# A change to a kernel

A Trainium2 kernel in raw Bass. Each change is traced through the code before it is run; then its result is given, and at the end why.

## The inputs

From the reference program:

~~~python
kernel_name = 'mk_cond_resid_d2_seqx_r4_1578d0'
~~~

The reference program's inputs, by name, type and shape:

~~~text
x: float32 [8, 256, 1024]
condB_coeff: float32 [8]
itok_B_0_23: int32 [8]
mask_Bx4096x4096_ik1: int32 [8, 1024, 1024]
L0_cond_W: float32 [1024, 1024]
L0_cond_b: float32 [1024]
L1_cond_W: float32 [1024, 1024]
L1_cond_b: float32 [1024]
L1_cond_lora_As: float32 [32, 1024, 16]
L1_cond_lora_Bs: float32 [32, 16, 1024]
~~~

## The kernel

This version passes the check below.

~~~python
from contextlib import ExitStack
import concourse.bass as bass
from concourse import mybir
ALU = mybir.AluOpType
ACT = mybir.ActivationFunctionType
F32 = mybir.dt.float32
F32R = mybir.dt.float32r
I32 = mybir.dt.int32
P = 128
BANK = 512
RING = 4
SCALING = 2.0
def cond_residual_two_layers(nc, x, coeff, slot_ids, mask, w0, b0, w1, b1, lora_a, lora_b, out):
    NB, T, D = x.shape
    SLOTS, _, R = lora_a.shape
    KT = D // P
    ST = T // P
    NH = D // BANK
    PAIR = BANK // T
    XG = KT // PAIR
    NG = 3
    EDGES = (0, 352, 696, R + D)
    WG = 2 * KT
    W1C = 2 * NH
    LR = 4 * R
    KS = LR + 2
    assert PAIR == 2 and ST == 2 and NH == 2 and XG == 4 and LR == 64
    with ExitStack() as ctx:
        def sb(name, shape, dt):
            return ctx.enter_context(nc.sbuf_tensor(name, shape, dt))
        def sem(name):
            return ctx.enter_context(nc.semaphore(name))
        ident = sb("ident", [P, P], F32)
        coeff_all = sb("coeff_all", [P, NB], F32)
        coeff_pairs = sb("coeff_pairs", [P, NB, 2], F32)
        coeff_now = sb("coeff_now", [P, 2], F32)
        ids = sb("ids", [1, NB], I32)
        b0_rows = sb("b0_rows", [KT, P], F32)
        b0_cols = sb("b0_cols", [P, KT], F32)
        w_stage = sb("w_stage", [P, 2, 2 * D], F32)
        w0_t = sb("w0_t", [P, KT, D], F32)
        w1_hi = sb("w1_hi", [P, KT, R + D], F32R)
        w1_lo = sb("w1_lo", [P, KT, R + D], F32R)
        masks = sb("masks", [P, RING, D], I32)
        sums = masks[:].bitcast(F32)
        wc_hi = sb("wc_hi", [P, RING, D], F32R)
        wc_lo = sb("wc_lo", [P, RING, D], F32R)
        x_rows = sb("x_rows", [P, ST, D], F32)
        x_hi = sb("x_hi", [P, KT, T], F32R)
        x_lo = sb("x_lo", [P, KT, T], F32R)
        y_hi = sb("y_hi", [P, KT, T], F32R)
        y_lo = sb("y_lo", [P, KT, T], F32R)
        a_raw = sb("a_raw", [P, KT, R], F32)
        b_raw = sb("b_raw", [P, D], F32)
        b_stack = sb("b_stack", [P, D], F32R)
        h_rows = sb("h_rows", [P, ST, KS], F32R)
        h_stack = sb("h_stack", [KS, T], F32R)
        z_rows = sb("z_rows", [P, ST, D], F32)
        y_ps = [ctx.enter_context(nc.psum_tensor(f"y_ps{j}", [P, BANK], F32)) for j in range(XG)]
        z_ps = [ctx.enter_context(nc.psum_tensor(f"z_ps{j}", [P, BANK], F32)) for j in range(NG)]
        t_ps = ctx.enter_context(nc.psum_tensor("t_ps", [P, BANK], F32))
        consts_in = sem("consts_in")
        ids_in = sem("ids_in")
        b1_in = sem("b1_in")
        x_part_in = [sem(f"x_part_in{g}") for g in range(XG)]
        x_in = sem("x_in")
        w0_in = [sem(f"w0_in{k}") for k in range(KT)]
        w1_in = [sem(f"w1_in{c}") for c in range(W1C)]
        mask_in = [sem(f"mask_in{j}") for j in range(RING)]
        lora_in = sem("lora_in")
        z_out = [sem(f"z_out{s}") for s in range(ST)]
        ident_zero = sem("ident_zero")
        ident_done = sem("ident_done")
        pairs_done = sem("pairs_done")
        b1_done = sem("b1_done")
        ones_done = sem("ones_done")
        diag_done = sem("diag_done")
        lora_hi_done = sem("lora_hi_done")
        lora_lo_done = sem("lora_lo_done")
        b0_ps = sem("b0_ps")
        b0_done = sem("b0_done")
        wt_ps = sem("wt_ps")
        w0_left = sem("w0_left")
        w0_right = sem("w0_right")
        w1_hi_done = sem("w1_hi_done")
        w1_lo_done = sem("w1_lo_done")
        xt_ps = sem("xt_ps")
        x_hi_done = sem("x_hi_done")
        x_lo_done = sem("x_lo_done")
        coeff_set = sem("coeff_set")
        signed_done = sem("signed_done")
        sum_done = sem("sum_done")
        wc_hi_done = sem("wc_hi_done")
        wc_lo_done = sem("wc_lo_done")
        block_used = sem("block_used")
        y_full = sem("y_full")
        y_hi_done = sem("y_hi_done")
        y_lo_done = sem("y_lo_done")
        h_full = sem("h_full")
        h_hi_done = sem("h_hi_done")
        h_lo_done = sem("h_lo_done")
        ht_ps = sem("ht_ps")
        h_stacked = sem("h_stacked")
        z_full = sem("z_full")
        z_done = sem("z_done")
        x_v = x.rearrange("b (s p) d -> b p s d", p=P)
        mask_v = mask.rearrange("b (k p) o -> b k p o", p=P)
        out_v = out.rearrange("b (s p) n -> b s p n", p=P)
        w0_v = w0.rearrange("(a p) (q c) -> q p a c", p=P, c=P)
        w1_v = w1.rearrange("(h a p) (q c) -> h q p a c", p=P, h=NH, c=BANK)
        la_v = lora_a.rearrange("s (k p) r -> s p k r", p=P)
        stages = [w_stage[:, 0], w_stage[:, 1], z_rows[:].rearrange("p s n -> p (s n)")]
        w0_blocks = [stages[k // 2 % 3][:, k % 2 * D:(k % 2 + 1) * D].rearrange("p (a c) -> p a c", c=P)
                     for k in range(KT)]
        w1_chunks = [stages[(c + 1) % 3].rearrange("p (a c) -> p a c", c=BANK) for c in range(W1C)]
        def need(eng, s, n):
            if not (isinstance(n, int) and n <= 0):
                eng.wait_ge(s, n)
        def weight_bank(j):
            if j < WG:
                return z_ps[j % 2]
            return (z_ps + [t_ps])[j % 4] if j < WG + KT else y_ps[j % 4]
        def x_bank(b, g):
            if isinstance(b, int) and b == 0:
                return (t_ps, z_ps[2])[g % 2]
            return (t_ps, z_ps[2], t_ps, y_ps[3])[g]
        def block_read(eng, b, k):
            if k < 0:
                b, k = b - 1, k + KT
            if isinstance(b, int) and b < 0:
                return
            if k == KT - 1:
                eng.wait_ge(y_full, XG * b + XG)
            else:
                eng.wait_ge(block_used, (KT - 1) * b + k + 1)
        block = ctx.enter_context(nc.Block())
        @block.sync
        def _(sp):
            def load_x(b):
                need(sp, xt_ps, XG * b)
                sp.dma_start(x_rows[:], x_v[bass.ds(b, 1)].rearrange("a p s d -> (a p) s d")).then_inc(x_in, 16)
            def load_mask(b, k):
                need(sp, wc_lo_done, KT * b + k - RING + 1)
                sp.dma_start(masks[:, k % RING, :],
                             mask_v[bass.ds(b, 1), k].rearrange("a p o -> (a p) o")).then_inc(mask_in[k % RING], 16)
            def load_w0(k):
                need(sp, wt_ps, 2 * (k // 2 * 2 - 4))
                sp.dma_start(w0_blocks[k], w0_v[k]).then_inc(w0_in[k], 16)
            def load_w1(c):
                sp.wait_ge(wt_ps, 4 * (c + 2))
                sp.dma_start(w1_chunks[c], w1_v[c // 2, c % 2]).then_inc(w1_in[c], 16)
            def load_lora(b):
                slot = sp.value_load(ids[0:1, bass.ds(b, 1)], min_val=0, max_val=SLOTS - 1)
                need(sp, lora_lo_done, 2 * b)
                sp.dma_start(a_raw[:], la_v[bass.ds(slot, 1)].rearrange("a p k r -> (a p) k r")).then_inc(lora_in, 16)
                for j in range(4):
                    sp.dma_start(b_raw[j * R:(j + 1) * R, :],
                                 lora_b[bass.ds(slot, 1)].rearrange("a r o -> (a r) o")).then_inc(lora_in, 16)
            XC = D // XG
            for g in range(XG):
                sp.dma_start(x_rows[:, :, g * XC:(g + 1) * XC],
                             x_v[0][:, :, g * XC:(g + 1) * XC]).then_inc(x_part_in[g], 16)
                load_w0(g)
                load_mask(0, g)
            load_w0(4)
            load_mask(0, 4)
            load_w0(5)
            load_w0(6)
            sp.wait_ge(ids_in, 16)
            load_lora(0)
            load_mask(0, 5)
            load_w0(7)
            load_w1(0)
            load_mask(0, 6)
            load_mask(0, 7)
            load_w1(1)
            load_mask(1, 0)
            load_x(1)
            load_w1(2)
            load_mask(1, 1)
            load_w1(3)
            for k in range(2, KT):
                load_mask(1, k)
            with sp.Fori(1, NB - 1) as b:
                load_lora(b)
                load_x(b + 1)
                for k in range(KT):
                    load_mask(b + 1, k)
            load_lora(NB - 1)
        @block.gpsimd
        def _(pool):
            pool.memset(ident[:], 0.0).then_inc(ident_zero, 1)
            pool.wait_ge(ident_zero, 1)
            pool.affine_select(out=ident[:], in_=ident[:], compare_op=ALU.not_equal, fill=1.0, base=0,
                               pattern=[[-1, P]], channel_multiplier=1).then_inc(ident_done, 1)
            pool.wait_ge(consts_in, 32)
            pool.tensor_scalar(coeff_pairs[:, :, 0], coeff_all[:], 2.0, None, ALU.mult).then_inc(pairs_done, 1)
            pool.tensor_scalar(coeff_pairs[:, :, 1], coeff_all[:], -1.0, None, ALU.mult).then_inc(pairs_done, 1)
            pool.wait_ge(ident_done, 1)
            for k in range(KT):
                pool.wait_ge(w0_in[k], 16)
                blk = w0_blocks[k][:, k, :]
                pool.tensor_tensor(blk, blk, ident[:], ALU.add).then_inc(diag_done, 1)
            pool.wait_ge(diag_done, KT)
            pool.wait_ge(b1_in, 32)
            pool.tensor_copy(b_stack[LR:KS, :], b_raw[LR:KS, :]).then_inc(b1_done, 1)
            pool.wait_ge(b1_done, 1)
            pool.tensor_tensor(b_stack[LR:KS, :], b_raw[LR:KS, :], b_stack[LR:KS, :].bitcast(F32),
                               ALU.subtract).then_inc(b1_done, 1)
            pool.wait_ge(b1_done, 2)
            pool.tensor_copy(b_stack[LR:LR + 1, :], b_raw[LR:LR + 1, :]).then_inc(b1_done, 1)
            pool.wait_ge(b1_done, 3)
            def raise_w1(c):
                pool.wait_ge(w1_in[c], 16)
                for n in range(4):
                    blk = w1_chunks[c][:, n, n * P:(n + 1) * P]
                    pool.tensor_tensor(blk, blk, ident[:], ALU.add).then_inc(diag_done, 1)
            def lora_low(b):
                pool.wait_ge(lora_hi_done, 2 * (b + 1))
                pool.tensor_tensor(w1_lo[:, :, 0:R], a_raw[:], w1_hi[:, :, 0:R].bitcast(F32),
                                   ALU.subtract).then_inc(lora_lo_done, 1)
                pool.wait_ge(lora_lo_done, 2 * b + 1)
                pool.tensor_tensor(b_stack[2 * R:LR, :], b_raw[2 * R:LR, :],
                                   b_stack[2 * R:LR, :].bitcast(F32), ALU.subtract).then_inc(lora_lo_done, 1)
            raise_w1(0)
            lora_low(0)
            pool.wait_ge(lora_lo_done, 2)
            raise_w1(3)
            pool.wait_ge(diag_done, KT + 8)
            with pool.Fori(1, NB) as b:
                lora_low(b)
        @block.tensor
        def _(pe):
            def weight_group(j):
                if j < WG:
                    k, h = divmod(j, 2)
                    src = [w0_blocks[k][:, 4 * h + n, :] for n in range(4)]
                    if h == 0:
                        pe.wait_ge(w0_in[k], 16)
                        pe.wait_ge(diag_done, k + 1)
                else:
                    c, g = divmod(j - WG, 4)
                    src = [w1_chunks[c][:, n, g * P:(g + 1) * P] for n in range(4)]
                    if g == 0:
                        pe.wait_ge(w1_in[c], 16)
                        pe.wait_ge(diag_done, KT + (4, 4, 4, 8)[c])
                bank = weight_bank(j)
                if j < WG + 2:
                    need(pe, (w0_left, w0_right)[j % 2], j // 2)
                elif j < WG + 4:
                    pe.wait_ge(x_lo_done, XG)
                elif WG + KT <= j < WG + KT + 4:
                    pe.wait_ge(y_lo_done, PAIR * (j - WG - KT + 1))
                else:
                    pe.wait_ge(w1_lo_done, j - WG - 3)
                for n in range(4):
                    ins = pe.transpose(bank[:, n * P:(n + 1) * P], src[n], ident[:])
                ins.then_inc(wt_ps, 1)
            def x_group(b, g, first=False):
                if isinstance(b, int) and b == 0:
                    pe.wait_ge(x_part_in[g], 16)
                elif g == 0:
                    pe.wait_ge(x_in, 16 * b)
                if first:
                    if b == 0:
                        need(pe, x_lo_done, g - 1)
                    else:
                        pe.wait_ge(w1_lo_done, (8, 7, 8, 16)[g])
                if g == 1 and not (first and b == 0):
                    need(pe, z_done, NG * ST * (b - 1))
                if g == 2 and not (first and b == 0):
                    pe.wait_ge(x_lo_done, XG * b + 1)
                bank = x_bank(b, g)
                for n in range(PAIR):
                    for s in range(ST):
                        ins = pe.transpose(bank[:, n * T + s * P:n * T + (s + 1) * P],
                                           x_rows[:, s, (PAIR * g + n) * P:(PAIR * g + n + 1) * P], ident[:])
                ins.then_inc(xt_ps, 1)
            def layer0_block(b, k):
                if isinstance(b, int) and b == 0 and k % PAIR == 0:
                    pe.wait_ge(x_lo_done, k // PAIR + 1)
                elif k == 0:
                    pe.wait_ge(x_lo_done, XG * (b + 1))
                if k == 0:
                    need(pe, y_lo_done, KT * b)
                pe.wait_ge(wc_lo_done, KT * b + k + 1)
                for o in range(KT):
                    acc = y_ps[o // PAIR][:, (o % PAIR) * T:(o % PAIR + 1) * T]
                    for n, (w, xs) in enumerate(((wc_hi, x_hi), (wc_hi, x_lo), (wc_lo, x_hi))):
                        ins = pe.matmul(acc, w[:, k % RING, o * P:(o + 1) * P], xs[:, k, :],
                                        start=(k == 0 and o % PAIR == 0 and n == 0),
                                        stop=(k == KT - 1 and n == 2), skip_group_check=True)
                    if k == KT - 1 and o % PAIR == PAIR - 1:
                        ins.then_inc(y_full, 1)
                if k < KT - 1:
                    ins.then_inc(block_used, 1)
            def layer1_group(b, s, g, ks=range(KT), first=False, last=False):
                if ks[0] == 0:
                    need(pe, z_done, NG * (ST * b + s - 1) + g + 1)
                    if g == 2 and s == 0 and not last:
                        pe.wait_ge(x_lo_done, XG * (b + 1) + 2)
                    if s == 0 and g == 0:
                        pe.wait_ge(lora_lo_done, 2 * (b + 1))
                    if first and s == 0:
                        pe.wait_ge(w1_lo_done, (KT, 2 * KT, 2 * KT)[g])
                for k in ks:
                    if s == 0 and g == 0:
                        pe.wait_ge(y_lo_done, KT * b + k + 1)
                    for n, (ys, w) in enumerate(((y_hi, w1_hi), (y_hi, w1_lo), (y_lo, w1_hi))):
                        ins = pe.matmul(z_ps[g][:, 0:EDGES[g + 1] - EDGES[g]], ys[:, k, s * P:(s + 1) * P],
                                        w[:, k, EDGES[g]:EDGES[g + 1]],
                                        start=(k == 0 and n == 0), stop=(g == 0 and k == KT - 1 and n == 2),
                                        skip_group_check=True)
                if g == 0 and ks[-1] == KT - 1:
                    ins.then_inc(h_full, 1)
            def turn_h(b, s):
                if isinstance(b, int) and b == 0 and s == 0:
                    pe.wait_ge(ones_done, 1)
                pe.wait_ge(h_hi_done, 2 * (ST * b + s + 1))
                pe.wait_ge(h_lo_done, 2 * (ST * b + s + 1))
                pe.transpose(y_ps[s][0:KS, 0:P], h_rows[:, s, :].bitcast(F32), ident[:]).then_inc(ht_ps, 1)
            def close_group(b, s, g):
                lo = R if g == 0 else 0
                if isinstance(b, int) and b == 0 and s == 0 and g == 0:
                    pe.wait_ge(b1_done, 3)
                if g == 0:
                    pe.wait_ge(h_stacked, ST * b + s + 1)
                pe.matmul(z_ps[g][:, lo:EDGES[g + 1] - EDGES[g]], h_stack[0:KS, s * P:(s + 1) * P],
                          b_stack[0:KS, EDGES[g] + lo - R:EDGES[g + 1] - R],
                          start=False, stop=True, skip_group_check=True).then_inc(z_full, 1)
            def batch(b, first=False, last=False):
                for k in range(KT):
                    layer0_block(b, k)
                    if first:
                        if k == 0:
                            x_group(0, 3, True)
                        for j in (range(2 * k + 6, 2 * k + 8) if k < 5 else range(4 * k - 4, 4 * k) if k < 7 else ()):
                            weight_group(j)
                if not last:
                    x_group(b + 1, 0, first)
                    x_group(b + 1, 1, first)
                layer1_group(b, 0, 0, range(KT // 2), first, last)
                if first:
                    for j in range(24, 28):
                        weight_group(j)
                layer1_group(b, 0, 0, range(KT // 2, KT), first, last)
                if first:
                    for j in range(28, 32):
                        weight_group(j)
                for s in range(ST):
                    if s > 0:
                        layer1_group(b, s, 0, last=last)
                    layer1_group(b, s, 1, range(KT // 2), first, last)
                    turn_h(b, s)
                    layer1_group(b, s, 1, range(KT // 2, KT), first, last)
                    if not last:
                        x_group(b + 1, 2 + s, first)
                    close_group(b, s, 0)
                    close_group(b, s, 1)
                    layer1_group(b, s, 2, range(KT), first, last)
                    close_group(b, s, 2)
            pe.wait_ge(ident_done, 1)
            for g in range(2):
                x_group(0, g, True)
                weight_group(2 * g)
                weight_group(2 * g + 1)
            pe.wait_ge(consts_in, 32)
            pe.transpose(y_ps[0][:, 0:KT], b0_rows[:], ident[0:KT, 0:KT]).then_inc(b0_ps, 1)
            x_group(0, 2, True)
            weight_group(4)
            weight_group(5)
            pe.wait_ge(b0_done, 1)
            batch(0, first=True)
            with pe.Fori(1, NB - 1) as b:
                batch(b)
            batch(NB - 1, last=True)
        @block.scalar
        def _(act):
            def set_coeff(b):
                need(act, signed_done, KT * b)
                act.activation(coeff_now[:], coeff_pairs[:, bass.ds(b, 1), :].rearrange("p a n -> p (a n)"),
                               ACT.Copy).then_inc(coeff_set, 1)
                act.wait_ge(coeff_set, b + 1)
            def signed_mask(b, k):
                act.wait_ge(mask_in[k % RING], 16 * (2 * b + k // RING + 1))
                act.activation(sums[:, k % RING, :], masks[:, k % RING, :], ACT.Identity,
                               bias=coeff_now[:, 1:2], scale=coeff_now[:, 0:1]).then_inc(signed_done, 1)
            def weights_high(b, k):
                act.wait_ge(sum_done, KT * b + k + 1)
                block_read(act, b, k - RING)
                act.activation(wc_hi[:, k % RING, :], sums[:, k % RING, :], ACT.Copy).then_inc(wc_hi_done, 1)
            def step(b, k, more=True, first=False):
                if first and k == 0:
                    weights_high(b, k)
                if k < KT - 1:
                    signed_mask(b, k + 1)
                elif more:
                    set_coeff(b + 1)
                    signed_mask(b + 1, 0)
                if not (first and k == 0):
                    weights_high(b, k)
            def x_high(b, g):
                act.wait_ge(xt_ps, XG * b + g + 1)
                act.activation(x_hi[:, PAIR * g:PAIR * (g + 1), :], x_bank(b, g)[:].rearrange(
                    "p (n t) -> p n t", n=PAIR), ACT.Copy).then_inc(x_hi_done, 1)
            def w0_left_copy(k):
                act.wait_ge(wt_ps, 2 * k + 1)
                act.activation(w0_t[:, k, 0:BANK], weight_bank(2 * k)[:], ACT.Copy).then_inc(w0_left, 1)
            def w1_high(j):
                act.wait_ge(wt_ps, j + 1)
                h, k = divmod(j - WG, KT)
                act.activation(w1_hi[:, k, R + h * BANK:R + (h + 1) * BANK], weight_bank(j)[:],
                               ACT.Copy).then_inc(w1_hi_done, 1)
            def y_high(b, g):
                act.wait_ge(y_full, XG * b + g + 1)
                for o in range(PAIR * g, PAIR * (g + 1)):
                    act.activation(y_hi[:, o, :], y_ps[g][:, (o % PAIR) * T:(o % PAIR + 1) * T], ACT.Identity,
                                   bias=b0_cols[:, o:o + 1]).then_inc(y_hi_done, 1)
            def h_high(b, s):
                act.wait_ge(h_full, ST * b + s + 1)
                for n in (0, 2):
                    act.activation(h_rows[:, s, n * R:(n + 1) * R], z_ps[0][:, 0:R], ACT.Copy,
                                   scale=SCALING).then_inc(h_hi_done, 1)
            def h_copy(b, s):
                act.wait_ge(ht_ps, ST * b + s + 1)
                act.activation(h_stack[:, s * P:(s + 1) * P], y_ps[s][0:KS, 0:P], ACT.Copy).then_inc(h_stacked, 1)
            def z_copy(b, s, g):
                act.wait_ge(z_full, NG * (ST * b + s) + g + 1)
                if g == 0:
                    need(act, z_out[s], 16 * b)
                lo = R if g == 0 else 0
                act.activation(z_rows[:, s, EDGES[g] + lo - R:EDGES[g + 1] - R],
                               z_ps[g][:, lo:EDGES[g + 1] - EDGES[g]], ACT.Copy).then_inc(z_done, 1)
            def store(b, s):
                act.wait_ge(z_done, NG * (ST * b + s + 1))
                act.dma_start(out_v[bass.ds(b, 1), s].rearrange("a p n -> (a p) n"),
                              z_rows[:, s, :]).then_inc(z_out[s], 16)
            def lora_high(b):
                act.wait_ge(lora_in, 16 * 5 * (b + 1))
                need(act, z_full, NG * ST * b)
                act.activation(w1_hi[:, :, 0:R], a_raw[:], ACT.Copy).then_inc(lora_hi_done, 1)
                act.activation(b_stack[0:LR, :], b_raw[0:LR, :], ACT.Copy).then_inc(lora_hi_done, 1)
            def batch(b, first=False, last=False):
                for k in range(0 if first else RING, KT):
                    step(b, k, not last and not first, first)
                    if first and k < 2:
                        x_high(0, k + 2)
                    if first and k < KT - 2:
                        w0_left_copy(k + 2)
                    if first and k >= KT - 2:
                        for j in range(4 * k - 8, 4 * k - 4):
                            w1_high(j)
                    if k == RING + 1:
                        lora_high(b)
                for g in range(XG):
                    y_high(b, g)
                if not last:
                    x_high(b + 1, 0)
                    x_high(b + 1, 1)
                if first:
                    for j in range(24, 28):
                        w1_high(j)
                    set_coeff(b + 1)
                    signed_mask(b + 1, 0)
                else:
                    if not last:
                        step(b + 1, 0)
                h_high(b, 0)
                if first:
                    for j in range(28, 32):
                        w1_high(j)
                    step(b + 1, 0)
                h_copy(b, 0)
                if not last:
                    x_high(b + 1, 2)
                    step(b + 1, 1)
                z_copy(b, 0, 0)
                z_copy(b, 0, 1)
                if not last:
                    step(b + 1, 2)
                z_copy(b, 0, 2)
                store(b, 0)
                h_high(b, 1)
                h_copy(b, 1)
                if not last:
                    x_high(b + 1, 3)
                z_copy(b, 1, 0)
                z_copy(b, 1, 1)
                if not last:
                    step(b + 1, 3)
                z_copy(b, 1, 2)
                store(b, 1)
            act.dma_start(coeff_all[:], coeff.rearrange("(a n) -> a n", a=1).to_broadcast([P, NB])).then_inc(consts_in, 16)
            act.dma_start(b0_rows[:], b0.rearrange("(k p) -> k p", p=P)).then_inc(consts_in, 16)
            act.dma_start(ids[:], slot_ids.rearrange("(a n) -> a n", a=1)).then_inc(ids_in, 16)
            for j in range(2):
                act.dma_start(b_raw[LR + j:LR + j + 1, :], b1.rearrange("(a n) -> a n", a=1)).then_inc(b1_in, 16)
            x_high(0, 0)
            act.wait_ge(pairs_done, 2)
            set_coeff(0)
            signed_mask(0, 0)
            w0_left_copy(0)
            x_high(0, 1)
            w0_left_copy(1)
            act.wait_ge(b0_ps, 1)
            act.activation(b0_cols[:], y_ps[0][:, 0:KT], ACT.Copy).then_inc(b0_done, 1)
            act.wait_ge(b0_done, 1)
            batch(0, first=True)
            with act.Fori(1, NB - 1) as b:
                batch(b)
            batch(NB - 1, last=True)
            for s in range(ST):
                act.wait_ge(z_out[s], 16 * NB)
        @block.vector
        def _(dve):
            def weights_sum(b, k):
                dve.wait_ge(signed_done, KT * b + k + 1)
                if isinstance(b, int) and b == 0:
                    dve.wait_ge(w0_left, k + 1)
                    dve.wait_ge(w0_right, k + 1)
                dve.tensor_tensor(sums[:, k % RING, :], sums[:, k % RING, :], w0_t[:, k, :],
                                  ALU.add).then_inc(sum_done, 1)
            def weights_low(b, k):
                dve.wait_ge(wc_hi_done, KT * b + k + 1)
                dve.wait_ge(sum_done, KT * b + k + 1)
                dve.tensor_tensor(wc_lo[:, k % RING, :], sums[:, k % RING, :],
                                  wc_hi[:, k % RING, :].bitcast(F32), ALU.subtract).then_inc(wc_lo_done, 1)
            def step(b, k, more=True, first=False):
                if first and k == 0:
                    weights_low(b, k)
                if k < KT - 1:
                    weights_sum(b, k + 1)
                elif more:
                    weights_sum(b + 1, 0)
                if not (first and k == 0):
                    weights_low(b, k)
            def w0_right_copy(k):
                dve.wait_ge(wt_ps, 2 * k + 2)
                dve.tensor_copy(w0_t[:, k, BANK:D], weight_bank(2 * k + 1)[:]).then_inc(w0_right, 1)
            def x_low(b, g):
                dve.wait_ge(x_hi_done, XG * b + g + 1)
                dve.tensor_tensor(x_lo[:, PAIR * g:PAIR * (g + 1), :],
                                  x_bank(b, g)[:].rearrange("p (n t) -> p n t", n=PAIR),
                                  x_hi[:, PAIR * g:PAIR * (g + 1), :].bitcast(F32),
                                  ALU.subtract).then_inc(x_lo_done, 1)
            def w1_low(j):
                dve.wait_ge(w1_hi_done, j - WG + 1)
                h, k = divmod(j - WG, KT)
                dve.tensor_tensor(w1_lo[:, k, R + h * BANK:R + (h + 1) * BANK], weight_bank(j)[:],
                                  w1_hi[:, k, R + h * BANK:R + (h + 1) * BANK].bitcast(F32),
                                  ALU.subtract).then_inc(w1_lo_done, 1)
            def y_low(b, g):
                dve.wait_ge(y_hi_done, KT * b + PAIR * (g + 1))
                for o in range(PAIR * g, PAIR * (g + 1)):
                    dve.scalar_tensor_tensor(out=y_lo[:, o, :], in0=y_ps[g][:, (o % PAIR) * T:(o % PAIR + 1) * T],
                                             scalar=b0_cols[:, o:o + 1], in1=y_hi[:, o, :].bitcast(F32),
                                             op0=ALU.add, op1=ALU.subtract).then_inc(y_lo_done, 1)
            def h_low(b, s):
                dve.wait_ge(h_hi_done, 2 * (ST * b + s + 1))
                for n in (1, 3):
                    dve.scalar_tensor_tensor(out=h_rows[:, s, n * R:(n + 1) * R], in0=z_ps[0][:, 0:R], scalar=SCALING,
                                             in1=h_rows[:, s, 0:R].bitcast(F32),
                                             op0=ALU.mult, op1=ALU.subtract).then_inc(h_lo_done, 1)
            def batch(b, first=False, last=False):
                for k in range(0 if first else RING, KT):
                    step(b, k, not last and not first, first)
                    if first and k < 2:
                        x_low(0, k + 2)
                    if first and k < KT - 2:
                        w0_right_copy(k + 2)
                    if first and k >= KT - 2:
                        for j in range(4 * k - 8, 4 * k - 4):
                            w1_low(j)
                for g in range(XG):
                    y_low(b, g)
                if not last:
                    x_low(b + 1, 0)
                    x_low(b + 1, 1)
                if first:
                    for j in range(24, 28):
                        w1_low(j)
                    weights_sum(b + 1, 0)
                elif not last:
                    step(b + 1, 0)
                h_low(b, 0)
                if first:
                    for j in range(28, 32):
                        w1_low(j)
                    step(b + 1, 0)
                if not last:
                    x_low(b + 1, 2)
                    step(b + 1, 1)
                    step(b + 1, 2)
                h_low(b, 1)
                if not last:
                    x_low(b + 1, 3)
                    step(b + 1, 3)
            dve.memset(h_rows[:, :, LR:KS].bitcast(F32), 1.0).then_inc(ones_done, 1)
            x_low(0, 0)
            w0_right_copy(0)
            weights_sum(0, 0)
            x_low(0, 1)
            w0_right_copy(1)
            dve.wait_ge(b0_done, 1)
            batch(0, first=True)
            with dve.Fori(1, NB - 1) as b:
                batch(b)
            batch(NB - 1, last=True)
def kernel(x, condB_coeff, itok_B_0_23, mask_Bx4096x4096_ik1, L0_cond_W, L0_cond_b, L1_cond_W, L1_cond_b,
           L1_cond_lora_As, L1_cond_lora_Bs):
    import numpy as np
    import concourse.bacc as bacc
    from concourse.bass_utils import run_bass_kernel_spmd
    nc = bacc.Bacc("TRN2", target_bir_lowering=False, num_devices=1, dynamic_dma_scratch_size=1024)
    given = {"x": x, "coeff": condB_coeff, "slot_ids": itok_B_0_23, "mask": mask_Bx4096x4096_ik1,
             "w0": L0_cond_W, "b0": L0_cond_b, "w1": L1_cond_W, "b1": L1_cond_b,
             "lora_a": L1_cond_lora_As, "lora_b": L1_cond_lora_Bs}
    arrays, args = {}, []
    for name, a in given.items():
        a = np.ascontiguousarray(a)
        arrays[f"in_{name}"] = a
        args.append(nc.dram_tensor(f"in_{name}", a.shape, mybir.dt.from_np(a.dtype), kind="ExternalInput").ap())
    args.append(nc.dram_tensor("out", arrays["in_x"].shape, F32, kind="ExternalOutput").ap())
    cond_residual_two_layers(nc, *args)
    result = run_bass_kernel_spmd(nc, [arrays], core_ids=[0])
    return result.results[0]["out"]
~~~

## The check

Each version is built for the chip and then run in the instruction-level simulator with its race detector on. The run must end, and the outputs must be finite and agree with the reference within bounds. A version can fail by a data race, a semaphore race, a deadlock, NaN or inf, wrong values, a read of memory that it has not written, or a refusal by the build. The simulator fills memory that was never written with NaN and refuses most reads of bytes that still belong to an earlier tile. The race detector takes semaphore waits and drains, with what follows from them, as order. Queue order serves between TensorE's matmuls and transposes, except in the row-tile case below; on another engine it does not order a compute instruction's write after an earlier compute instruction's read, whatever the distance. It also counts as data races, when nothing orders them, two engines on one PSUM bank and 32-partition quadrant, reads included; two matmuls from different row tiles of one tiling mode into one bank and quadrant; and two Pool instructions in which different Q7 cores both read or both write the same 16 partitions, the cores being counted from each operand's start partition. A wait on an engine's compute instruction covers its earlier compute instructions. Most reads of SBUF or PSUM bytes last written under another tensor's name are refused, padding included.

## Change 1, to the kernel above

~~~diff
--- before.py
+++ after.py
@@ -74,6 +74,7 @@
         pairs_done = sem("pairs_done")
         b1_done = sem("b1_done")
         ones_done = sem("ones_done")
+        table_used = sem("table_used")
         diag_done = sem("diag_done")
         lora_hi_done = sem("lora_hi_done")
         lora_lo_done = sem("lora_lo_done")
@@ -157,29 +158,20 @@
                     sp.dma_start(b_raw[j * R:(j + 1) * R, :],
                                  lora_b[bass.ds(slot, 1)].rearrange("a r o -> (a r) o")).then_inc(lora_in, 16)
             XC = D // XG
-            for g in range(XG):
-                sp.dma_start(x_rows[:, :, g * XC:(g + 1) * XC],
-                             x_v[0][:, :, g * XC:(g + 1) * XC]).then_inc(x_part_in[g], 16)
-                load_w0(g)
-                load_mask(0, g)
-            load_w0(4)
-            load_mask(0, 4)
-            load_w0(5)
-            load_w0(6)
+            for k in range(KT):
+                if k % PAIR == 0:
+                    g = k // PAIR
+                    sp.dma_start(x_rows[:, :, g * XC:(g + 1) * XC],
+                                 x_v[0][:, :, g * XC:(g + 1) * XC]).then_inc(x_part_in[g], 16)
+                load_w0(k)
+                load_mask(0, k)
             sp.wait_ge(ids_in, 16)
             load_lora(0)
-            load_mask(0, 5)
-            load_w0(7)
-            load_w1(0)
-            load_mask(0, 6)
-            load_mask(0, 7)
-            load_w1(1)
+            for c in range(W1C):
+                load_w1(c)
             load_mask(1, 0)
             load_x(1)
-            load_w1(2)
-            load_mask(1, 1)
-            load_w1(3)
-            for k in range(2, KT):
+            for k in range(1, KT):
                 load_mask(1, k)
             with sp.Fori(1, NB - 1) as b:
                 load_lora(b)
@@ -193,23 +185,15 @@
             pool.wait_ge(ident_zero, 1)
             pool.affine_select(out=ident[:], in_=ident[:], compare_op=ALU.not_equal, fill=1.0, base=0,
                                pattern=[[-1, P]], channel_multiplier=1).then_inc(ident_done, 1)
-            pool.wait_ge(consts_in, 32)
-            pool.tensor_scalar(coeff_pairs[:, :, 0], coeff_all[:], 2.0, None, ALU.mult).then_inc(pairs_done, 1)
-            pool.tensor_scalar(coeff_pairs[:, :, 1], coeff_all[:], -1.0, None, ALU.mult).then_inc(pairs_done, 1)
             pool.wait_ge(ident_done, 1)
             for k in range(KT):
                 pool.wait_ge(w0_in[k], 16)
                 blk = w0_blocks[k][:, k, :]
                 pool.tensor_tensor(blk, blk, ident[:], ALU.add).then_inc(diag_done, 1)
-            pool.wait_ge(diag_done, KT)
-            pool.wait_ge(b1_in, 32)
-            pool.tensor_copy(b_stack[LR:KS, :], b_raw[LR:KS, :]).then_inc(b1_done, 1)
-            pool.wait_ge(b1_done, 1)
-            pool.tensor_tensor(b_stack[LR:KS, :], b_raw[LR:KS, :], b_stack[LR:KS, :].bitcast(F32),
-                               ALU.subtract).then_inc(b1_done, 1)
-            pool.wait_ge(b1_done, 2)
-            pool.tensor_copy(b_stack[LR:LR + 1, :], b_raw[LR:LR + 1, :]).then_inc(b1_done, 1)
-            pool.wait_ge(b1_done, 3)
+                if k == 0:
+                    pool.wait_ge(consts_in, 32)
+                    pool.tensor_scalar(coeff_pairs[:, :, 0], coeff_all[:], 2.0, None, ALU.mult).then_inc(pairs_done, 1)
+                    pool.tensor_scalar(coeff_pairs[:, :, 1], coeff_all[:], -1.0, None, ALU.mult).then_inc(pairs_done, 1)
             def raise_w1(c):
                 pool.wait_ge(w1_in[c], 16)
                 for n in range(4):
@@ -227,6 +211,14 @@
             pool.wait_ge(lora_lo_done, 2)
             raise_w1(3)
             pool.wait_ge(diag_done, KT + 8)
+            pool.wait_ge(b1_in, 32)
+            pool.tensor_copy(b_stack[LR:KS, :], b_raw[LR:KS, :]).then_inc(b1_done, 1)
+            pool.wait_ge(b1_done, 1)
+            pool.tensor_tensor(b_stack[LR:KS, :], b_raw[LR:KS, :], b_stack[LR:KS, :].bitcast(F32),
+                               ALU.subtract).then_inc(b1_done, 1)
+            pool.wait_ge(b1_done, 2)
+            pool.tensor_copy(b_stack[LR:LR + 1, :], b_raw[LR:LR + 1, :]).then_inc(b1_done, 1)
+            pool.wait_ge(b1_done, 3)
             with pool.Fori(1, NB) as b:
                 lora_low(b)
         @block.tensor
@@ -276,21 +268,29 @@
                         ins = pe.transpose(bank[:, n * T + s * P:n * T + (s + 1) * P],
                                            x_rows[:, s, (PAIR * g + n) * P:(PAIR * g + n + 1) * P], ident[:])
                 ins.then_inc(xt_ps, 1)
-            def layer0_block(b, k):
+            def layer0_block(b, k, high_first=False):
                 if isinstance(b, int) and b == 0 and k % PAIR == 0:
                     pe.wait_ge(x_lo_done, k // PAIR + 1)
                 elif k == 0:
                     pe.wait_ge(x_lo_done, XG * (b + 1))
                 if k == 0:
                     need(pe, y_lo_done, KT * b)
-                pe.wait_ge(wc_lo_done, KT * b + k + 1)
-                for o in range(KT):
-                    acc = y_ps[o // PAIR][:, (o % PAIR) * T:(o % PAIR + 1) * T]
-                    for n, (w, xs) in enumerate(((wc_hi, x_hi), (wc_hi, x_lo), (wc_lo, x_hi))):
-                        ins = pe.matmul(acc, w[:, k % RING, o * P:(o + 1) * P], xs[:, k, :],
-                                        start=(k == 0 and o % PAIR == 0 and n == 0),
-                                        stop=(k == KT - 1 and n == 2), skip_group_check=True)
-                    if k == KT - 1 and o % PAIR == PAIR - 1:
+                products = ((wc_hi, x_hi), (wc_hi, x_lo), (wc_lo, x_hi))
+                if high_first:
+                    pe.wait_ge(wc_hi_done, KT * b + k + 1)
+                    order = [(o, n) for n in range(2) for o in range(KT)] + [(o, 2) for o in range(KT)]
+                else:
+                    pe.wait_ge(wc_lo_done, KT * b + k + 1)
+                    order = [(o, n) for o in range(KT) for n in range(3)]
+                for o, n in order:
+                    if high_first and (o, n) == (0, 2):
+                        pe.wait_ge(wc_lo_done, KT * b + k + 1)
+                    w, xs = products[n]
+                    ins = pe.matmul(y_ps[o // PAIR][:, (o % PAIR) * T:(o % PAIR + 1) * T],
+                                    w[:, k % RING, o * P:(o + 1) * P], xs[:, k, :],
+                                    start=(k == 0 and o % PAIR == 0 and n == 0),
+                                    stop=(k == KT - 1 and n == 2), skip_group_check=True)
+                    if k == KT - 1 and o % PAIR == PAIR - 1 and n == 2:
                         ins.then_inc(y_full, 1)
                 if k < KT - 1:
                     ins.then_inc(block_used, 1)
@@ -301,8 +301,8 @@
                         pe.wait_ge(x_lo_done, XG * (b + 1) + 2)
                     if s == 0 and g == 0:
                         pe.wait_ge(lora_lo_done, 2 * (b + 1))
-                    if first and s == 0:
-                        pe.wait_ge(w1_lo_done, (KT, 2 * KT, 2 * KT)[g])
+                if first and s == 0:
+                    pe.wait_ge(w1_lo_done, (0, KT, KT)[g] + ks[-1] + 1)
                 for k in ks:
                     if s == 0 and g == 0:
                         pe.wait_ge(y_lo_done, KT * b + k + 1)
@@ -330,21 +330,26 @@
                           start=False, stop=True, skip_group_check=True).then_inc(z_full, 1)
             def batch(b, first=False, last=False):
                 for k in range(KT):
-                    layer0_block(b, k)
-                    if first:
-                        if k == 0:
-                            x_group(0, 3, True)
-                        for j in (range(2 * k + 6, 2 * k + 8) if k < 5 else range(4 * k - 4, 4 * k) if k < 7 else ()):
+                    layer0_block(b, k, first)
+                    if first and k + 2 < KT:
+                        if k % PAIR == 0:
+                            x_group(0, k // PAIR + 1, True)
+                        weight_group(2 * k + 4)
+                        weight_group(2 * k + 5)
+                    elif first:
+                        for j in range(4 * k - 8, 4 * k - 4):
                             weight_group(j)
-                if not last:
-                    x_group(b + 1, 0, first)
-                    x_group(b + 1, 1, first)
+                if not last and not first:
+                    x_group(b + 1, 0)
+                    x_group(b + 1, 1)
                 layer1_group(b, 0, 0, range(KT // 2), first, last)
                 if first:
                     for j in range(24, 28):
                         weight_group(j)
                 layer1_group(b, 0, 0, range(KT // 2, KT), first, last)
                 if first:
+                    x_group(1, 0, True)
+                    x_group(1, 1, True)
                     for j in range(28, 32):
                         weight_group(j)
                 for s in range(ST):
@@ -360,15 +365,13 @@
                     layer1_group(b, s, 2, range(KT), first, last)
                     close_group(b, s, 2)
             pe.wait_ge(ident_done, 1)
-            for g in range(2):
-                x_group(0, g, True)
-                weight_group(2 * g)
-                weight_group(2 * g + 1)
+            x_group(0, 0, True)
+            weight_group(0)
+            weight_group(1)
             pe.wait_ge(consts_in, 32)
             pe.transpose(y_ps[0][:, 0:KT], b0_rows[:], ident[0:KT, 0:KT]).then_inc(b0_ps, 1)
-            x_group(0, 2, True)
-            weight_group(4)
-            weight_group(5)
+            weight_group(2)
+            weight_group(3)
             pe.wait_ge(b0_done, 1)
             batch(0, first=True)
             with pe.Fori(1, NB - 1) as b:
@@ -389,16 +392,13 @@
                 act.wait_ge(sum_done, KT * b + k + 1)
                 block_read(act, b, k - RING)
                 act.activation(wc_hi[:, k % RING, :], sums[:, k % RING, :], ACT.Copy).then_inc(wc_hi_done, 1)
-            def step(b, k, more=True, first=False):
-                if first and k == 0:
-                    weights_high(b, k)
+            def step(b, k, more=True):
                 if k < KT - 1:
                     signed_mask(b, k + 1)
                 elif more:
                     set_coeff(b + 1)
                     signed_mask(b + 1, 0)
-                if not (first and k == 0):
-                    weights_high(b, k)
+                weights_high(b, k)
             def x_high(b, g):
                 act.wait_ge(xt_ps, XG * b + g + 1)
                 act.activation(x_hi[:, PAIR * g:PAIR * (g + 1), :], x_bank(b, g)[:].rearrange(
@@ -441,35 +441,41 @@
                 act.activation(w1_hi[:, :, 0:R], a_raw[:], ACT.Copy).then_inc(lora_hi_done, 1)
                 act.activation(b_stack[0:LR, :], b_raw[0:LR, :], ACT.Copy).then_inc(lora_hi_done, 1)
             def batch(b, first=False, last=False):
-                for k in range(0 if first else RING, KT):
-                    step(b, k, not last and not first, first)
-                    if first and k < 2:
-                        x_high(0, k + 2)
-                    if first and k < KT - 2:
-                        w0_left_copy(k + 2)
-                    if first and k >= KT - 2:
-                        for j in range(4 * k - 8, 4 * k - 4):
-                            w1_high(j)
-                    if k == RING + 1:
-                        lora_high(b)
+                if first:
+                    for k in range(KT):
+                        if k > 0:
+                            if k % PAIR == 0:
+                                x_high(0, k // PAIR)
+                            w0_left_copy(k)
+                            signed_mask(0, k)
+                        weights_high(0, k)
+                        if k == KT - 2:
+                            lora_high(0)
+                    for j in range(16, 20):
+                        w1_high(j)
+                else:
+                    for k in range(RING, KT):
+                        step(b, k, not last)
+                        if k == RING + 1:
+                            lora_high(b)
                 for g in range(XG):
                     y_high(b, g)
-                if not last:
+                if first:
+                    for j in range(20, 28):
+                        w1_high(j)
+                elif not last:
                     x_high(b + 1, 0)
                     x_high(b + 1, 1)
-                if first:
-                    for j in range(24, 28):
-                        w1_high(j)
-                    set_coeff(b + 1)
-                    signed_mask(b + 1, 0)
-                else:
-                    if not last:
-                        step(b + 1, 0)
+                    step(b + 1, 0)
                 h_high(b, 0)
                 if first:
+                    x_high(1, 0)
+                    x_high(1, 1)
                     for j in range(28, 32):
                         w1_high(j)
-                    step(b + 1, 0)
+                    set_coeff(1)
+                    signed_mask(1, 0)
+                    step(1, 0)
                 h_copy(b, 0)
                 if not last:
                     x_high(b + 1, 2)
@@ -495,13 +501,14 @@
             act.dma_start(ids[:], slot_ids.rearrange("(a n) -> a n", a=1)).then_inc(ids_in, 16)
             for j in range(2):
                 act.dma_start(b_raw[LR + j:LR + j + 1, :], b1.rearrange("(a n) -> a n", a=1)).then_inc(b1_in, 16)
+            act.wait_ge(ones_done, 1)
+            act.activation(coeff_now[:], h_rows[:, 0, LR:KS].bitcast(F32), ACT.Identity).then_inc(table_used, 1)
+            act.wait_ge(table_used, 1)
             x_high(0, 0)
             act.wait_ge(pairs_done, 2)
             set_coeff(0)
+            w0_left_copy(0)
             signed_mask(0, 0)
-            w0_left_copy(0)
-            x_high(0, 1)
-            w0_left_copy(1)
             act.wait_ge(b0_ps, 1)
             act.activation(b0_cols[:], y_ps[0][:, 0:KT], ACT.Copy).then_inc(b0_done, 1)
             act.wait_ge(b0_done, 1)
@@ -525,15 +532,12 @@
                 dve.wait_ge(sum_done, KT * b + k + 1)
                 dve.tensor_tensor(wc_lo[:, k % RING, :], sums[:, k % RING, :],
                                   wc_hi[:, k % RING, :].bitcast(F32), ALU.subtract).then_inc(wc_lo_done, 1)
-            def step(b, k, more=True, first=False):
-                if first and k == 0:
-                    weights_low(b, k)
+            def step(b, k, more=True):
                 if k < KT - 1:
                     weights_sum(b, k + 1)
                 elif more:
                     weights_sum(b + 1, 0)
-                if not (first and k == 0):
-                    weights_low(b, k)
+                weights_low(b, k)
             def w0_right_copy(k):
                 dve.wait_ge(wt_ps, 2 * k + 2)
                 dve.tensor_copy(w0_t[:, k, BANK:D], weight_bank(2 * k + 1)[:]).then_inc(w0_right, 1)
@@ -562,31 +566,37 @@
                                              in1=h_rows[:, s, 0:R].bitcast(F32),
                                              op0=ALU.mult, op1=ALU.subtract).then_inc(h_lo_done, 1)
             def batch(b, first=False, last=False):
-                for k in range(0 if first else RING, KT):
-                    step(b, k, not last and not first, first)
-                    if first and k < 2:
-                        x_low(0, k + 2)
-                    if first and k < KT - 2:
-                        w0_right_copy(k + 2)
-                    if first and k >= KT - 2:
-                        for j in range(4 * k - 8, 4 * k - 4):
-                            w1_low(j)
+                if first:
+                    for k in range(KT):
+                        if k + 1 < KT:
+                            if (k + 1) % PAIR == 0:
+                                x_low(0, (k + 1) // PAIR)
+                            w0_right_copy(k + 1)
+                        weights_low(0, k)
+                        if k + 1 < KT:
+                            weights_sum(0, k + 1)
+                    for j in range(16, 20):
+                        w1_low(j)
+                else:
+                    for k in range(RING, KT):
+                        step(b, k, not last)
                 for g in range(XG):
                     y_low(b, g)
-                if not last:
+                if first:
+                    for j in range(20, 28):
+                        w1_low(j)
+                elif not last:
                     x_low(b + 1, 0)
                     x_low(b + 1, 1)
-                if first:
-                    for j in range(24, 28):
-                        w1_low(j)
-                    weights_sum(b + 1, 0)
-                elif not last:
                     step(b + 1, 0)
                 h_low(b, 0)
                 if first:
+                    x_low(1, 0)
+                    x_low(1, 1)
                     for j in range(28, 32):
                         w1_low(j)
-                    step(b + 1, 0)
+                    weights_sum(1, 0)
+                    step(1, 0)
                 if not last:
                     x_low(b + 1, 2)
                     step(b + 1, 1)
@@ -599,8 +609,6 @@
             x_low(0, 0)
             w0_right_copy(0)
             weights_sum(0, 0)
-            x_low(0, 1)
-            w0_right_copy(1)
             dve.wait_ge(b0_done, 1)
             batch(0, first=True)
             with dve.Fori(1, NB - 1) as b:
~~~

### Trace

**Step 1, the hunks in order.**
- New semaphore `table_used`.
- sync: each `load_w0(k)` is now followed by `load_mask(0, k)`, and the x part g comes at k = 2g. All four `load_w1` come before `load_mask(1, 0)` and `load_x(1)`.
- gpsimd: the `coeff_pairs` ops move behind the first diagonal add. The b1 rows of `b_stack` move behind `raise_w1(3)`. `wait_ge(diag_done, KT)` goes away.
- tensor, `layer0_block`: with `high_first`, products 0 and 1 run on `wc_hi_done` and product 2 on `wc_lo_done`.
- tensor, `layer1_group`: the `w1_lo_done` wait becomes `(0, KT, KT)[g] + ks[-1] + 1`, and is no longer inside `ks[0] == 0`.
- tensor, `batch`: weight groups 2k+4 and 2k+5 for k < 6, then 16..19 and 20..23. `x_group(1, 0)` and `x_group(1, 1)` move behind the second half of layer 1's group 0. The prologue shrinks.
- scalar: `step` loses `first`; there is a new first-batch loop; w1 copies 20..27 come after `y_high`; a dummy activation goes into `coeff_now`.
- vector: the matching loop, with `w1_low` 20..27 after `y_low`.

Constants: KT=8, XG=4, WG=16, R=16, EDGES=(0,352,696,1040).

**Step 2, sync order.** Can the queue block what PE needs? `load_w0(6)` and `load_w0(7)` need wt_ps ≥ 4, that is groups 0..3, which read blocks 0 and 1 of stage 0. Mask loads 4..7 need wc_lo_done ≥ 1..4. x part 3 sits behind mask 5 (wc_lo_done ≥ 2), and PE wants it after block 4, when the count is 5. `load_w1(0..3)` wait for wt_ps 8, 12, 16 and 20, the last readers of stages 1, 2, 0 and 1. Nothing circular appears. `load_x(1)` waits for xt_ps ≥ 4, which protects `x_rows`.

**Step 3, Pool.** The `coeff_pairs` ops and diagonal adds all start at partition 0, so the cores agree. The b1 ops start at partition 64. Is there a wait on both sides? Before them stands `pool.wait_ge(diag_done, KT + 8)`, and after them `pool.wait_ge(b1_done, 3)`. The first `lora_low(0)` op starts at 0, and the second follows `wait_ge(lora_lo_done, 2 * b + 1)`. PE's `wait_ge(b1_done, 3)` still precedes the first `close_group`, and Pool gets there once w1_in[3] arrives at wt_ps ≥ 20. Those two switches are guarded.

**Step 4, the dummy activation.** It reads `h_rows[:, 0, LR:KS]` as F32. The vector memset writes those bytes and increments `ones_done`, for which ACT waits. Its output `coeff_now` is rewritten only after `wait_ge(table_used, 1)`. Shapes are [128, 2] on both sides. Identity without an explicit bias takes a default whose storage is not printed.

**Step 5, first batch, first trips.** PE: x group 0 in t_ps, groups 0 and 1 in z_ps[0] and z_ps[1], then b0 in y_ps[0]. Groups 2 and 3 wait for w0_left ≥ 1 and w0_right ≥ 1. ACT copies left 0 before `signed_mask(0, 0)`, so DVE's sum 0 can run. Block 0 waits for wc_hi_done ≥ 1, then wc_lo_done ≥ 1. DVE meanwhile does right copy 1 (wt_ps ≥ 4, issued before batch 0), then low 0, then sum 1.
PE then does x group 1 in z_ps[2], and groups 4 and 5 on w0_left and w0_right ≥ 2. DVE at k=1 needs x_hi_done 2, which ACT gives at k=2 after weights_high(0, 1), whose sum is made. That runs.

**Step 6, middle and last trips.** At k=4 PE's x group 3 takes z_ps[2] after x_lo_done ≥ 2. ACT's high 4 waits for block_used ≥ 1 and mask_in[0] ≥ 32. Block 6 needs x_lo_done ≥ 4, made by DVE at k=5 after ACT's `x_high(0, 3)` at k=6; the transposes were issued after block 4. After block 6, groups 16 and 17 wait for w0_left and w0_right ≥ 8, made by ACT at k=7 and DVE at k=6. No cycle.

**Step 7, the start flags with the new order.** For n=0 the order is o=0..7. o=0 starts and clears bank y_ps[0]; o=1 overwrites columns 256..511 on clear bits. No start follows in that bank, so the partial sums stay. `y_full` is incremented at n=2 on odd o, after all products of its bank.

**Step 8, banks of groups 16..23.** `return (z_ps + [t_ps])[j % 4] if j < WG + KT` gives 16→z_ps[0], 17→z_ps[1], 18→z_ps[2], 19→t_ps, then 20→z_ps[0], 21→z_ps[1], 22→z_ps[2], 23→t_ps. Group 20 waits for w1_lo_done ≥ 1, so group 16 has been read. After block 7 PE fills z_ps[0] with group 20. Its readers are `w1_high(20)` and `w1_low(20)`, the latter raising w1_lo_done to 5.

**Step 9, who next writes z_ps[0]?** `layer1_group(b, 0, 0, range(KT // 2), first, last)` has g=0 and ks 0..3. The z_done wait has count -2 and vanishes. `lora_lo_done ≥ 2` is a Pool count. The changed line gives `w1_lo_done ≥ 0 + 3 + 1 = 4`. That covers the operand columns, since groups 16..19 hold k=0..3 of the first half. Does it cover the bank? Release needs count 5.
The remaining waits are `y_lo_done ≥ k + 1`, at most 4. On ACT the order is w1_high 16..19, y_high 0..3, w1_high 20..27; on DVE it is w1_low 16..19, y_low 0..3, w1_low 20..27. So y_lo_done 1..4 says nothing of either read of group 20; those reads come later on their queues.

**Step 10, the effect.** The first matmul into z_ps[0] has start=True and may run once y_lo_done is 1, while ACT is still in y_high 1..3. `w1_high(20)` waits for just `wt_ps ≥ 21`, true already. Two engines thus touch one bank and all its quadrants with nothing between them, which the Trainium skill's PSUM page names as a collision that the hardware does not arbitrate. Group 20's transposed weights would be overwritten too, spoiling w1_hi and w1_lo for k=4.

**Step 11, remaining places.** The second half waits for count 8, too late for the first. g=1 waits for 12 and then 16, enough for columns 336..679. `x_group(1, 0)` uses t_ps after count 8, past group 23; `x_group(1, 1)` uses z_ps[2] after 7, past group 22. Groups 24..27 take y_ps banks after y_lo_done 2..8. The faulty wait does not stop ACT or DVE, so no hang hides the fault.

**Step 12, weighing.** One fault stands: the lowered wait frees z_ps[0] for layer 1 before group 20 has been read by ACT and DVE. It is unordered on every schedule. Wrong values would follow, but the race detector should meet the unordered accesses first. Forecast: a data race on z_ps[0].

Verdict before the run: it fails with a data race (chance of passing: 3 in 100).

### Result

The version failed with a data race.

~~~text
PsumBankConflict: PSUM bank conflict (core 0): PE WRITE(z_ps0) and the earlier Activation READ(z_ps0) both use PSUM bank 4, partitions 0-31, and nothing orders them: the earlier instruction is Activation instruction #51 and engine PE is only synchronized with Activation instructions through #44.
Prior Instruction I-1876 : ACT Activation wait:S[wt_ps]>=21 out=[dt.float32r@w1_hi_set+4176:[[8320, 128], [1, 512]]] in=[dt.float32@z_ps0_set:[[512, 128], [1, 512]], 0, 1, 0] func=ActivationFunctionType.Copy  update:S[w1_hi_done]++1
Current Instruction I-698 :  PE Matmult wait:S[y_lo_done]>=1 out=[dt.float32@z_ps0_set:[[512, 128], [1, 352]]] in=[dt.float32r@w1_hi_set:[[8320, 128], [1, 352]], dt.float32r@y_hi_set:[[2048, 128], [1, 128]]] start_tensor_calc=True stop_tensor_calc=False tile_size=(128, 128) tile_position=(0, 0) 
~~~

## Trying a fix

Step 9 found it: the PE matmul waiting for y_lo_done>=1 overwrites z_ps0, bank 4, unordered with w1_high(20), the Activation read waiting for wt_ps>=21. Count 4 must be 5. Step 11 overlooked the same slip: turn_h(0, 0) enters y_ps[0] after count 12, but group 28 needs 13.

~~~diff
--- before.py
+++ after.py
@@ -303,5 +303,5 @@
                         pe.wait_ge(lora_lo_done, 2 * (b + 1))
                 if first and s == 0:
-                    pe.wait_ge(w1_lo_done, (0, KT, KT)[g] + ks[-1] + 1)
+                    pe.wait_ge(w1_lo_done, (0, KT, KT)[g] + min(ks[-1] + 2, KT))
                 for k in ks:
                     if s == 0 and g == 0:
~~~

The counts become 5 and 8 for g=0, 13 and 16 for g=1, and 16 for g=2. Each w1_low follows its w1_high, so counts 5 and 13 release z_ps[0] and y_ps[0] from both readers. The new risk is a circular wait, but groups 20 and 28 are transposed earlier, and their copies await only work already issued. No count exceeds 16. A later hidden fault remains possible, though unlikely. Chance of passing: 91 in 100.

The patched version passed the check.

The run confirms that the kernel passes with counts 5 and 13 in place of 4 and 12; the patched version was not run on a chip. The patch cures both faults. The wait for 13 stands earlier than it must: the first half of group 1 needs 12 for its operands, and only `turn_h(0, 0)` needs 13, so that wait could stand in `turn_h` instead. No run tested 13 alone.

## Why change 1 failed

A PSUM bank and quadrant that two engines touch needs an order between them, whatever columns the operands need. The rule comes from the message and the Trainium skill's PSUM page, by which the chip does not arbitrate, so a chip is exposed too (not run). Before the change, waits for 8 and 16 stood ahead of the first matmul into `z_ps[0]` and of `turn_h(0, 0)`, and protected both banks.

The trace in hindsight. Steps 8 to 10 decided it and hold. Step 12 is false in "One fault stands". Step 11 checked 12 and 16 as "enough for columns 336..679" and passed over the transpose of h, which writes `y_ps[0]` between those two waits. No message reports this second fault, so it rests on the code. The passing run bears out the forecast that the raised counts close no cycle. Step 4 left the storage of the default bias open; the patched version keeps that activation and passes, which does not show where it lies.

To carry over. When a wait is lowered to the operands that the next matmuls read, recount it also as the release of every PSUM bank written behind it that no other wait releases, including later writes such as the transpose of h.
